# A change to a kernel

A Trainium2 kernel in raw Bass. Each change is traced through the code before it is run; then its result is given, and at the end why.

## The inputs

From the reference program:

~~~python
kernel_name = 'mk_prb_d2_jaxref_r8_7fa0b8'
~~~

The reference program's inputs, by name, type and shape:

~~~text
L0_attn_x: float32 [8, 512, 128]
L0_attn_Wk: float32 [128, 128]
L0_attn_Wq: float32 [128, 128]
L0_attn_Wv: float32 [128, 128]
L0_attn_Wo: float32 [128, 128]
L0_attn_bo: float32 [128]
L0_attn_kln_w: float32 [8]
L0_attn_kln_b: float32 [8]
L0_attn_qln_w: float32 [8]
L0_attn_qln_b: float32 [8]
L0_ffn_norm_gamma: float32 [128]
L0_ffn_slot_norm_gamma: float32 [128]
L0_ffn_slot_embeds: float32 [8, 64, 128]
L0_ffn_w1: float32 [8, 128, 512]
L0_ffn_b1: float32 [8, 512]
L0_ffn_w2: float32 [8, 512, 128]
L0_ffn_b2: float32 [8, 128]
L1_attn_w_q12: float32 [128, 256]
L1_attn_w_k12: float32 [128, 256]
L1_attn_w_v: float32 [128, 128]
L1_attn_lambda_q1: float32 [128]
L1_attn_lambda_k1: float32 [128]
L1_attn_lambda_q2: float32 [128]
L1_attn_lambda_k2: float32 [128]
L1_ffn_ln1_weight: float32 [128]
L1_ffn_ln1_bias: float32 [128]
L1_ffn_ln2_weight: float32 [128]
L1_ffn_ln2_bias: float32 [128]
L1_ffn_qkv_weight: float32 [256, 128]
L1_ffn_proj_weight: float32 [128, 128]
L1_ffn_router_weight: float32 [128, 8]
L1_ffn_moe_w1: float32 [8, 128, 512]
L1_ffn_moe_w2: float32 [8, 512, 128]
~~~

## The kernel

This version passes the check below. Parts that the changes do not touch are left out, as marked.

~~~python
from contextlib import ExitStack
import concourse.bass as bass
from concourse import mybir
ALU = mybir.AluOpType
ACT = mybir.ActivationFunctionType
F32 = mybir.dt.float32
F32R = mybir.dt.float32r
BF16 = mybir.dt.bfloat16
X = mybir.AxisListType.X
P = 128
B, T, D = 8, 512, 128
NT = T // P
TILES = B * NT
H, HD = 16, 8
# ... lines 15 to 21 left out
class Chain:
    def __init__(self, eng, sem):
        self.eng, self.sem, self.start, self.n, self.it, self.per = eng, sem, 0, 0, 0, 0
    def loop(self, it, per):
        self.start, self.n, self.it, self.per = self.start + self.n, 0, it, per
    def end_loop(self, times):
        assert self.n == self.per, (self.n, self.per)
        self.start, self.n, self.it, self.per = self.start + times * self.per, 0, 0, 0
    def link(self, ins):
        self.n += 1
        ins.then_inc(self.sem, 1)
        self.eng.wait_ge(self.sem, self.it * self.per + (self.start + self.n))
def at(half, par, per, n):
    return half * (2 * per) + (par * per + n)
# ... lines 36 to 56 stand in the diff
NDM = len(DMISC)
DBEFORE = {name: n + 1 for n, name in enumerate(DMISC)}
DBEFORE.update({name: DMISC.index(name) + 2 for name in ("Y", "T0", "T1", "T2", "T3")})
SEEN = ((0, 3, 4, 7), (1, 2, 5, 6))
def build(nc, x_in, wqkv_in, wo_in, bo_in, qlnw_in, qlnb_in, klnw_in, klnb_in, gam_in, sgam_in, slots_in,
# ... lines 62 to 64 left out
    with ctx:
        def sb(name, shape, dt=F32, at=None):
            return (at or ctx).enter_context(nc.sbuf_tensor(name, shape, dt))
        def sem(name):
            return ctx.enter_context(nc.semaphore(name))
        pair01 = [ctx.enter_context(nc.psum_tensor(f"banks{i}", [P, 2, 512], F32)) for i in range(4)]
        bank = [pair01[i // 2][:, i % 2, :] for i in range(8)]
        banks2 = [pair01[i][:] for i in range(3)]
        x = sb("x", [P, TILES, D])
        ident = sb("ident", [P, P])
# ... lines 75 to 78 left out
        wo = sb("wo", [P, D])
# ... lines 80 to 108 left out
        identb = Bm("identb", [P, P], BF16)
        mask_q, mask_k = Bm("mask_q", [P, P], BF16), Bm("mask_k", [P, P], BF16)
# ... lines 111 to 113 left out
        qs, ks = Bm("qs", [P, 2, NT, H * SL], F32R), Bm("ks", [P, 2, NT, H * SL], F32R)
        vp = Bm("vp", [P, 2, NT, H * SL])
        kt_ = Bm("kt", [P, 2, T], F32R)
        kp = Bm("kp", [P, NG, G, T], F32R)
        qt1, qt2 = Bm("qt1", [P, 2, T], F32R), Bm("qt2", [P, 2, T], F32R)
        mneg = Bm("mneg", [P, 2, NT, G])
        pt = Bm("pt", [P, 2, G, T])
        ot = Bm("ot", [P, 2, T])
        orc = Bm("orc", [P, NT, G])
        atok = Bm("atok", [P, NT, D])
        aT = Bm("aT", [P, T])
        B_in, B_const = sem("B_ln_in"), sem("B_constants")
        B_qk, B_bo = sem("B_qk_split"), sem("B_bo_added")
        B_mf, B_me = sem("B_misc_full"), sem("B_misc_empty")
        B_kp = [sem(f"B_kp{i}") for i in range(NG)]
        B_s1, B_mx, B_m = sem("B_scores_q"), sem("B_max"), sem("B_max_in_q")
# ... lines 130 to 142 stand in the diff
        gam, sgam = C("gam", [P, D]), C("sgam", [P, D])
        se, sn = C("se", [P, 4, D]), C("sn", [P, 4, D])
        sns = C("sns", [P, 4, 3])
        snT = C("snT", [P, ES])
        xf = C("xf", [P, TILES])
        xfa = C("xfa", [P, 3, TILES])
# ... lines 149 to 198 left out
        qk = D1("qk", [P, 4, T])
# ... lines 200 to 254 left out
        def _(sp):
# ... lines 256 to 259 left out
            sp.dma_start(wo[:], wo_in).then_inc(s_w, 16)
# ... lines 261 to 288 left out
                    sp.dma_start(cst[:, par, :, :].rearrange("p m n -> p (m n)"),
                                 comb_dram[bass.ds(hb * 2 + par, 1)].squeeze(0)).then_inc(C_st[par], 16)
            sp.wait_ge(C_os, TILES + 4)
# ... lines 292 to 305 stand in the diff
            sp.dma_start(wr[:], wr_in).then_inc(D_in, 16)
            sp.dma_start(wqkv1[:], wqkv1_in).then_inc(D_in, 16)
            sp.dma_start(wqk[:, 0:2 * D], wq12_in).then_inc(D_in, 16)
# ... lines 309 to 320 left out
            sp.wait_ge(G_ys, EXP * TILES + 4)
# ... lines 322 to 324 left out
        def _(pool):
# ... lines 326 to 331 left out
            pool.wait_ge(C_os, TILES + 4)
# ... lines 333 to 341 left out
            own.link(g.memset(vp[:], 0.0))
            g.memset(ks[:].bitcast(F32).rearrange("p a t (h s) -> p (a t h) s", s=SL)[:, :, 3 * HD:3 * HD + 2], 1.0)
            own.link(g.memset(vp[:].rearrange("p a t (h s) -> p (a t h) s", s=SL)[:, :, HD:HD + 1], 1.0))
            g.memset(kp[:].bitcast(F32), 0.0).then_inc(B_const, 1)
            pool.wait_ge(B_in, 16 * 4)
            for n in range(2):
                own.link(g.tensor_scalar(lnw[:, n * H:(n + 1) * H, :], ln8[:, n:n + 1, :].broadcast_to([P, H, HD]),
                                         float(HD) ** -0.5 if n == 0 else 1.0, 0.0, ALU.mult, ALU.add))
                own.link(g.tensor_scalar(lnb[:, n * H:(n + 1) * H, :], ln8[:, 2 + n:3 + n, :].broadcast_to([P, H, HD]),
                                         float(HD) ** -0.5 if n == 0 else 1.0, 0.0, ALU.mult, ALU.add))
            pool.wait_ge(B_const, 1)
            pool.sem_inc(B_done, 2)
            with pool.Fori(0, B // 2) as hb:
                own.loop(hb, 2 * NT * 3)
                for par in range(2):
                    pool.wait_ge(B_done, at(hb, par, 1, 1))
                    for t in range(NT):
                        i = hb * (2 * NT) + (par * NT + t)
                        src = qkv[:, bass.ds(i, 1), 0:2 * D].squeeze(1).rearrange("p (h c) -> p h c", c=HD)
                        q_ = qs[:, par, t, :].rearrange("p (h s) -> p h s", s=SL)
                        k_ = ks[:, par, t, :].rearrange("p (h s) -> p h s", s=SL)
                        own.link(g.tensor_tensor(n1[:], src, rst8[:, bass.ds(i, 1), :].squeeze(1).unsqueeze(2)
                                                 .broadcast_to([P, 2 * H, HD]), ALU.mult))
                        own.link(g.tensor_tensor(n1[:], n1[:], lnw[:], ALU.mult))
                        g.tensor_tensor(qn[:], n1[:], lnb[:], ALU.add)
                        for dst, h0 in ((q_[:, :, 0:2 * HD].rearrange("p h (a c) -> p h a c", a=2), 0),
                                        (k_[:, :, :].rearrange("p h (a c) -> p h a c", a=4)[:, :, 0:3:2, :], H)):
                            g.tensor_tensor(dst, n1[:, h0:h0 + H, :].unsqueeze(2).broadcast_to([P, H, 2, HD]),
                                                   lnb[:, h0:h0 + H, :].unsqueeze(2).broadcast_to([P, H, 2, HD]),
                                                   ALU.add)
                        g.memset(q_[:, :, 3 * HD:3 * HD + 2].bitcast(F32), 0.0)
                        own.link(g.tensor_copy(vp[:, par, t, :].rearrange("p (h s) -> p h s", s=SL)[:, :, 0:HD],
                                      qkv[:, bass.ds(i, 1), 2 * D:3 * D].squeeze(1).rearrange("p (h c) -> p h c", c=HD)))
                        g.tensor_tensor(q_[:, :, 2 * HD:3 * HD], qn[:, 0:H, :], q_[:, :, 0:HD].bitcast(F32), ALU.subtract)
                        g.tensor_tensor(k_[:, :, HD:2 * HD], qn[:, H:2 * H, :], k_[:, :, 0:HD].bitcast(F32),
                                        ALU.subtract).then_inc(B_qk, 1)
# ... lines 378 to 383 stand in the diff
            pool.sem_inc(D_pv, 8)
            pool.sem_inc(D_sr, 4)
            pool.sem_inc(D_gr, 4)
            with pool.Fori(0, NT) as j:
                for par in range(2):
# ... lines 389 to 402 left out
                    g.tensor_tensor(sc[:].rearrange("p n t h -> p n t h"), sc[:],
                                    smx[:].unsqueeze(2).broadcast_to([P, 4, S1, H]), ALU.subtract).then_inc(D_sub, 1)
# ... lines 405 to 430 left out
            with pool.Fori(0, B // 2) as hb:
                for par in range(2):
                    pool.wait_ge(F_xf, at(hb, par, 1, 1) + 2)
                    pool.sem_inc(turns, 1)
                    g.tensor_copy(xfT[:, bass.ds(hb * (2 * T) + par * T, T)], xfs[:, par, :]).then_inc(F_cp, 1)
        @block.vector
        def _(dve):
# ... lines 438 to 443 left out
            v.tensor_tensor(w8, w8, wsum[:].unsqueeze(2).broadcast_to([P, 2 * H, HD]), ALU.add).then_inc(A_wc, 1)
# ... lines 445 to 474 left out
            v.reciprocal(rst8[:], rst8[:]).then_inc(A_done, 1)
# ... lines 476 to 532 left out
            v.reciprocal(crs[:], csum[:]).then_inc(C_crs, 1)
            dve.sem_inc(C_pp, 2)
            with dve.Fori(0, EXP // 2) as pr:
                for par in range(2):
# ... lines 537 to 539 left out
                    v.tensor_scalar(pair[:, :, par * SLOTS:(par + 1) * SLOTS],
                                    bank[4 + par][:].rearrange("p (b s) -> p b s", b=B),
                                    b2[:, bass.ds(pr * 2 + par, 1)], None, ALU.add).then_inc(C_es, 1)
            dve.wait_ge(C_crs, 1)
            with dve.Fori(0, B // 2) as hb:
                for par in range(2):
                    for t in range(NT):
                        i = hb * (2 * NT) + (par * NT + t)
                        xi = x[:, bass.ds(i, 1), :].squeeze(1)
# ... lines 549 to 594 stand in the diff
                own.link(ins)
                for i in range(8):
                    ins = v.bn_aggr(st[:, 8 * c + i, :], bn6[:, i, :])
# ... lines 598 to 600 left out
            own.link(v.reciprocal(rstd[:], sd[:]))
# ... lines 602 to 615 left out
            with dve.Fori(0, B // 2) as hb:
                own.loop(hb, 2 * (NT * 2 + NT * 3 + 3))
                for par in range(2):
                    def norm_tiles():
                        dve.wait_ge(D_done, at(hb, par, 1, 1))
                        for t in range(NT):
# ... lines 622 to 628 left out
                            v.tensor_tensor(ly[:, par, t, :], ly[:, par, t, :], ln1b[:], ALU.add).then_inc(D_ly, 1)
                    def dve_max2(u):
                        dve.wait_ge(D_sf, at(hb, par, 8, u + 1))
                        v.tensor_reduce(dmx[:, u % 4:u % 4 + 1], bank[2 + u % 4][:], X, ALU.max).then_inc(D_mx, 1)
# ... lines 633 to 644 left out
                    def turned_d(t):
                        dve.wait_ge(D_mf, at(hb, par, NDM, DMISC.index(f"T{t}") + 1))
# ... lines 647 to 664 left out
            with dve.Fori(0, NT) as j:
                own.loop(j, 2 * 5)
                for par in range(2):
                    off = 0
                    for n, s_ in enumerate(SEEN[par]):
# ... lines 670 to 677 left out
                        last = v.tensor_reduce(sc[:, n, 0:s_ + 1, :],
# ... lines 679 to 687 left out
                    for n, s_ in enumerate(SEEN[par]):
                        w = (s_ + 1) * P
                        dve.wait_ge(D_pv, at(j, par, 8, 2 * n + 2) + 8)
                        last = v.tensor_reduce(gun[:, n, :], prodv[:, off:off + w].rearrange("p (t c) -> p c t", c=P),
# ... lines 692 to 695 left out
                    for n, s_ in enumerate(SEEN[par]):
                        last = v.tensor_tensor(ao[:, bass.ds(j + s_ * NT, 1), :].rearrange("p a (h c) -> p (a h) c", c=HD),
# ... lines 698 to 712 left out
            with dve.Fori(0, B // 2) as hb:
                own.loop(hb, 2 * 4)
                for par in range(2):
# ... lines 716 to 721 left out
                    for t in range(NT):
                        last = v.bn_stats(bn6[:, t, :], ha[:, bass.ds(i0 + t, 1), :].squeeze(1))
                    own.link(last)
                    dve.sem_inc(turns, 1)
                    for t in range(NT):
                        last = v.bn_aggr(mv[:, t, :], bn6[:, t, :])
# ... lines 728 to 784 left out
            with dve.Fori(0, EXP) as e:
                with dve.Fori(0, B) as c:
                    for t in range(NT):
# ... lines 788 to 790 left out
                        v.scalar_tensor_tensor(out=xi, in0=bank[4 + t][:, 0:D],
                                               scalar=gate[:, bass.ds(i, 1), bass.ds(e, 1)].squeeze(1), in1=xi,
                                               op0=ALU.mult, op1=ALU.add).then_inc(G_ys, 1)
        @block.scalar
        def _(act):
# ... lines 796 to 801 left out
            with act.Fori(0, B) as b:
                for t in range(NT + 1):
                    if t < NT:
                        act.wait_ge(A_xTp, b * NT + (t + 1))
                        act.wait_ge(A_qp, b * NT + (t + 1))
                        a.copy(xTA[:, t % 2, :], bank[t % 2][:, 0:P]).then_inc(A_xTs, 1)
# ... lines 808 to 813 left out
            act.wait_ge(A_ss, TILES + 2)
# ... lines 815 to 819 left out
            a.copy(snT[:], bank[0][:]).then_inc(C_sns, 1)
# ... lines 821 to 823 left out
            with act.Fori(0, B // 2) as hb:
                for par in range(2):
                    def turned(k):
                        act.wait_ge(C_tp, at(hb, par, 9, k + 1) + 9)
                        src = bank[(9 * par + k) % 2][:]
                        if k == 0:
                            a.copy(xgT[:, par, :], src).then_inc(C_ta, 1)
                        else:
                            if k == 1:
                                act.wait_ge(C_cw[par], hb * 16 + 16)
                            a.copy(comb[:, par, :, (k - 1) * P:k * P],
                                   src.rearrange("p (m n) -> p m n", m=4)).then_inc(C_ta, 1)
                    def expo(u):
                        act.wait_ge(C_mx, at(hb, par, 8, u + 1))
                        act.wait_ge(C_tp, at(hb, par, 9, u + 6) if u < 4 else at(hb, par, 9, u - 2) + 9)
                        i = hb * (2 * NT) + (par * NT + u)
                        acc = csum[:, bass.ds(i, 1)] if u < 4 else esum[:, u % 4:u % 4 + 1]
                        a.activation(ec[:, u % 4, :], bank[2 + u % 4][:], ACT.Exp, bias=nmax[:, u % 4:u % 4 + 1],
                                     accum_out=acc).then_inc(C_ex, 1)
# ... lines 843 to 854 left out
                    a.copy(slotsT[:, bass.ds(hb * 2 + par, 1), :].squeeze(1), bank[6][:]).then_inc(C_ss2, 1)
            act.sem_inc(C_ep, 1)
            with act.Fori(0, EXP // 2) as pr:
# ... lines 858 to 861 left out
                        a.activation(hT[:, j, :], bank[j][:], ACT.Gelu,
                                     bias=b1[:, bass.ds(pr * (2 * NJ) + (par * NJ + j), 1)]).then_inc(C_hs, 1)
                for q in range(2):
# ... lines 865 to 909 stand in the diff
            a.activation(var2[:], var2[:], ACT.Sqrt, bias=eps[:, 0:1]).then_inc(D_sd, 1)
            act.wait_ge(D_lam, 1)
            a.activation(lms[:, 2:4], lms[:, 0:2], ACT.Exp).then_inc(D_le, 1)
            act.sem_inc(D_df, 4)
            with act.Fori(0, B // 2) as hb:
                own.loop(hb, 2 * 8)
                for par in range(2):
                    def out_of(name, dst, src):
                        act.wait_ge(D_mf, at(hb, par, NDM, DMISC.index(name) + 1))
                        a.copy(dst, src).then_inc(D_me, 1)
# ... lines 920 to 925 left out
                    for m in range(2):
                        act.wait_ge(D_mf, at(hb, par, NDM, DMISC.index(f"G{m}") + 1))
                        a.copy(q1[:, bass.ds(i0 + 2 * m, 2), :], bank[7 - m][:].rearrange("p (t c) -> p t c", c=2 * D)
                               ).then_inc(D_me, 1)
                    for u in range(8):
# ... lines 931 to 934 left out
                        else:
                            act.wait_ge(D_mf, at(hb, par, NDM, DMISC.index(f"T{u // 2 - 2}") + 1))
# ... lines 937 to 939 left out
            with act.Fori(0, NT) as j:
                for par in range(2):
                    act.wait_ge(D_sub, at(j, par, 1, 1))
                    a.activation(sc[:], sc[:], ACT.Exp, scale=float(HD) ** -0.5).then_inc(D_se, 1)
            act.wait_ge(D_sq, 1)
            a.activation(oms[:], oms[:], ACT.Sqrt, bias=eps[:, 0:1]).then_inc(D_rms, 1)
            with act.Fori(0, B // 2) as hb:
                for par in range(2):
                    act.wait_ge(F_aof, at(hb, par, 1, 1) + 2)
                    a.copy(aoT[:, par, :], bank[par][:]).then_inc(F_at, 1)
# ... lines 950 to 952 left out
            with act.Fori(0, B // 2) as hb:
                for par in range(2):
                    act.wait_ge(F_xp, at(hb, par, 1, 1) + 2)
                    act.wait_ge(F_cp, at(hb, par, 1, 1))
                    a.copy(xfs[:, par, :], bank[4 + par][:]).then_inc(F_xf, 1)
            act.wait_ge(F_d, 1)
            a.activation(r4[:], r4[:], ACT.Exp).then_inc(F_e, 1)
# ... lines 960 to 967 left out
        def _(pe):
            t_ = nc.tensor
# ... lines 970 to 973 left out
            with pe.Fori(0, B) as b:
                for t in range(NT + 1):
                    if t < NT:
                        pe.wait_ge(A_xn, b * NT + (t + 1))
                        pe.wait_ge(A_xTs, b * NT + (t + 1))
                        t_.transpose(bank[t % 2][:, 0:P], xnA[:, t, :], ident[:]).then_inc(A_xTp, 1)
# ... lines 980 to 995 left out
            with pe.Fori(0, B // 2) as hb:
                for par in range(2):
                    def turn(k, blocks):
# ... lines 999 to 1007 left out
                    def logits(u):
# ... lines 1009 to 1011 left out
                        t_.matmul(bank[2 + u % 4][:], left, right, start=True, stop=True).then_inc(C_lg, 1)
# ... lines 1013 to 1061 left out
            with pe.Fori(0, B // 2) as hb:
                for par in range(2):
                    pe.wait_ge(C_st[par], hb * 16 + 16)
                    for t in range(NT):
                        pe.wait_ge(C_os, at(hb, par, NT, t + 1))
                        for m in range(4):
                            ins = t_.matmul(bank[t][:, 0:D], cst[:, par, m, t * P:(t + 1) * P],
# ... lines 1069 to 1162 stand in the diff
            with pe.Fori(0, B // 2) as hb:
                for par in range(2):
                    def misc(name, work):
                        n = DMISC.index(name)
                        pe.wait_ge(D_me, at(hb, par, NDM, DBEFORE[name]))
                        work().then_inc(D_mf, 1)
                    def turn(bk, blocks):
                        for n, blk in enumerate(blocks):
# ... lines 1171 to 1195 left out
                    def weigh(t):
                        pe.wait_ge(D_me, at(hb, par, NDM, DMISC.index(f"T{t}") + 1) + 2)
# ... lines 1198 to 1201 left out
                    for u in range(8):
                        t, h = divmod(u, 2)
                        pe.wait_ge(D_ex, at(hb, par, 8, u + 1))
                        if u == 0:
                            pe.wait_ge(D_me, at(hb, par, NDM, DMISC.index("P3") + 1) + 2)
# ... lines 1207 to 1316 left out
~~~

## The check

Each version is built for the chip and then run in the instruction-level simulator with its race detector on. The run must end, and the outputs must be finite and agree with the reference within bounds. A version can fail by a data race, a semaphore race, a deadlock, NaN or inf, wrong values, a read of memory that it has not written, or a refusal by the build. The simulator fills memory that was never written with NaN and refuses most reads of bytes that still belong to an earlier tile.

## Change 1, to the kernel above

~~~diff
--- before.py
+++ after.py
@@ -36,21 +36,64 @@
 G = 4
 NG = H // G
 SL = 32
-def units(g):
-    for i in range(10):
-        if g < NG and i < 8:
-            yield "q", g, i
-        if 1 <= g <= NG and i >= 2:
-            yield "k", g - 1, i - 2
-def rings():
-    order = [u for g in range(NG + 1) for u in units(g)]
-    last = [order[-1 - (len(order) - 1 - r) % 3] for r in range(3)]
-    place = {}
-    for n, u in enumerate(order):
-        before = order[n - 3] if n >= 3 else last[n]
-        place[u] = (n % 3, before, n < 3)
-    return place
-RING = rings()
+AHEAD = 12.5
+PG = 2 * NG
+def item_times():
+    for g in range(PG):
+        for i in range(8):
+            yield 8 * g + i, ("q", g, i)
+            yield 8 * g + i + 11.3, ("k", g, i)
+        for kt in range(NT):
+            yield 8 * g + 2 * kt + 14.5, ("pv", g, kt)
+        yield 8 * g - 11.2, ("K", g, 0)
+        yield 8 * g - 4.8, ("Q", g, 0)
+        yield 8 * g + 9.6, ("Z", g, 0)
+        yield 8 * g + 22.4, ("O", g, 0)
+        if g % NG == NG - 1:
+            yield 8 * g + 21.5, ("D", g, 0)
+            yield 8 * g + 24.0, ("A", g, 0)
+            yield 8 * g + 28.0, ("W", g, 0)
+def round_order():
+    items, early = [], set()
+    for time, item in item_times():
+        if time < AHEAD:
+            time += 8 * PG
+            early.add(item)
+        items.append((time, item))
+    return [item for _, item in sorted(items)], early
+ORDER, EARLY = round_order()
+STREAMS = {
+    "q": [x for x in ORDER if x[0] == "q"], "k": [x for x in ORDER if x[0] == "k"],
+    "pv": [x for x in ORDER if x[0] == "pv"], "ot": [x for x in ORDER if x[0] == "pv" and x[2] == NT - 1],
+    "rows": [x for x in ORDER if x[0] == "q" and x[2] == 7],
+    "misc": [x for x in ORDER if x[0] in "KQZOAW"],
+    **{f"K{g}": [x for x in ORDER if x[0] == "K" and x[1] % NG == g] for g in range(NG)},
+}
+def passed(stream, it, ahead, kind, g, i):
+    item = (kind, g % PG, i)
+    names = STREAMS[stream]
+    back = ahead + g // PG - (item in EARLY)
+    return it * len(names) + ((2 + back) * len(names) + names.index(item) + 1)
+UNITS = [x for x in ORDER if x[0] in "qk"]
+def unit_before(item):
+    n = UNITS.index(item)
+    if n >= 3:
+        return n % 3, UNITS[n - 3], False
+    return n, UNITS[-1 - (len(UNITS) - 1 - n) % 3], True
+class Skip:
+    def __init__(self, eng, sem, stream, times=1):
+        self.eng, self.sem, self.names, self.times = eng, sem, STREAMS[stream], times
+        self.past(-len(self.names))
+    def past(self, given):
+        n = given
+        while n < len(self.names) and (n < 0 or self.names[n] not in EARLY):
+            n += 1
+        if n > given:
+            if given > 0:
+                self.eng.wait_ge(self.sem, self.times * (len(self.names) + given))
+            self.eng.sem_inc(self.sem, self.times * (n - given))
+    def after(self, item):
+        self.past(self.names.index(item) + 1)
 LAMBDA_INIT = 0.8
 DSCALE = float(D) ** -0.25
 DMISC = ["Y", "L", "P0", "P1", "P2", "P3", "V", "G0", "G1", "T0", "T1", "T2", "T3", "O"]
@@ -130,13 +173,7 @@
         B_s2, B_ex = sem("B_scores_k"), sem("B_exp")
         B_pv, B_ot = sem("B_pv"), sem("B_o_in_sbuf")
         B_done = sem("B_batch_done")
-        MISC = ["K0", "Q0", "K1", "Q1"]
-        for g_ in range(1, 6):
-            MISC += [f"Z{g_ - 1}"] if g_ <= 4 else []
-            MISC += [f"O{g_ - 2}"] if g_ >= 2 else []
-            MISC += [f"K{g_ + 1}", f"Q{g_ + 1}"] if g_ <= 2 else []
-        MISC += ["A", "W"]
-        NM = len(MISC)
+        B_end = sem("B_over")
         memB.close()
         memC = ctx.enter_context(ExitStack())
         C = lambda name, shape, dt=F32: sb("C_" + name, shape, dt, at=memC)
@@ -292,14 +329,26 @@
             for n, w in enumerate((qlnw_in, klnw_in, qlnb_in, klnb_in)):
                 sp.dma_start(ln8[:, n, :], w.partition_broadcast(P)).then_inc(B_in, 16)
             sp.wait_ge(B_const, 1)
-            with sp.Fori(0, B) as b:
-                for g in range(NG):
-                    sp.wait_ge(B_me, b * NM + (MISC.index(f"K{g}") + 2))
+            def spread_keys(it, first):
+                skips = [Skip(sp, B_kp[g], f"K{g}", 64) for g in range(NG)] if first else None
+                for item in STREAMS["misc"]:
+                    kind, g, _ = item
+                    if kind != "K" or (first and item not in EARLY):
+                        continue
+                    sp.wait_ge(B_me, passed("misc", it, item in EARLY, kind, g, 0))
                     for r in range(G):
                         rows = slice(SL * r, SL * r + SL)
-                        sp.dma_start(kp[rows, g, r, :].bitcast(F32), kt_[rows, g % 2, :].bitcast(F32)).then_inc(B_kp[g], 16)
-            sp.wait_ge(B_me, NM * B + 1)
-            sp.wait_ge(B_done, B + 2)
+                        sp.dma_start(kp[rows, g % NG, r, :].bitcast(F32), kt_[rows, g % 2, :].bitcast(F32)
+                                     ).then_inc(B_kp[g % NG], 16)
+                    if first:
+                        skips[g % NG].after(item)
+            spread_keys(-1, True)
+            with sp.Fori(0, B // 2) as it:
+                spread_keys(it, False)
+            for g in range(NG):
+                sp.wait_ge(B_kp[g], 64 * 2 * (B // 2 + 2))
+            sp.sem_inc(B_end, 1)
+            sp.wait_ge(B_end, 5)
             for dst, src in ((ln1w, ln1w_in), (ln1b, ln1b_in), (ln2w, ln2w_in), (ln2b, ln2b_in)):
                 sp.dma_start(dst[:], src.partition_broadcast(P)).then_inc(D_in, 16)
             sp.dma_start(wproj[:], wproj_in).then_inc(D_in, 16)
@@ -378,6 +427,10 @@
                     xb = x[:, bass.ds(hb * (2 * NT) + par * NT, NT), :]
                     g.tensor_tensor(xb, xb, bo[:].unsqueeze(1).broadcast_to([P, NT, D]), ALU.add).then_inc(B_bo, 1)
             own.end_loop(B // 2)
+            pool.wait_ge(B_done, B + 2)
+            pool.sem_inc(B_qk, 2 * NT)
+            pool.sem_inc(B_end, 1)
+            pool.wait_ge(B_end, 5)
             pool.wait_ge(D_sd, 1)
             own.link(g.memset(sc[:], NEG))
             pool.wait_ge(D_me, NDM * B + 2)
@@ -549,46 +602,60 @@
                         dve.wait_ge(C_op, at(hb, par, NT, t + 1) + 2 * NT)
                         v.scalar_tensor_tensor(out=xi, in0=bank[t][:, 0:D], scalar=crs[:, bass.ds(i, 1)], in1=xi,
                                                op0=ALU.mult, op1=ALU.add).then_inc(C_os, 1)
-            with dve.Fori(0, B // 2) as hb:
-                own.loop(hb, 2 * NG * 3)
-                for par in range(2):
-                    def dve_max_q(g, i):
-                        qt, hp = divmod(i, 2)
-                        dve.wait_ge(B_s1, at(hb, par, 8 * NG, 8 * g + i + 1))
-                        ring = RING["q", g, i][0]
-                        src = banks2[ring][:, :, 0:(qt + 1) * P]
-                        ins = v.tensor_reduce(mneg[:, g % 2, qt, 2 * hp:2 * hp + 2], src, X, ALU.max, negate=True)
-                        ins.then_inc(B_mx, 1)
-                    def dve_m_rows(g):
-                        dve.wait_ge(B_mx, at(hb, par, 8 * NG, 8 * g + 8))
-                        rows = qs[:, par, :, :].rearrange("p t (h s) -> p t h s", s=SL)[:, :, G * g:G * g + G, :]
-                        own.link(v.tensor_copy(rows[:, :, :, 3 * HD], mneg[:, g % 2, :, :]))
-                        v.tensor_tensor(rows[:, :, :, 3 * HD + 1], mneg[:, g % 2, :, :],
-                                        rows[:, :, :, 3 * HD].bitcast(F32), ALU.subtract).then_inc(B_m, 1)
-                    def normalise(g):
-                        dve.wait_ge(B_mf, at(hb, par, NM, MISC.index(f"O{g}") + 1))
-                        o = bank[6][:].rearrange("p (t h s) -> p t h s", t=NT, h=G)
-                        own.link(v.reciprocal(orc[:], o[:, :, :, HD]))
-                        if g == 0:
-                            dve.wait_ge(B_mf, at(hb, par, NM, 0) + 1)
-                        own.link(v.tensor_tensor(
-                            atok[:, :, g * G * HD:(g + 1) * G * HD].rearrange("p t (h c) -> p t h c", c=HD),
-                            o[:, :, :, 0:HD], orc[:].unsqueeze(3).broadcast_to([P, NT, G, HD]), ALU.mult))
-                        dve.sem_inc(B_me, 1)
-                    for g in range(NG + 2):
-                        for i in range(8):
-                            if g < NG:
-                                dve_max_q(g, i)
-                            if i == 3 and g >= 2:
-                                normalise(g - 2)
-                        if g < NG:
-                            dve_m_rows(g)
-                    dve.wait_ge(B_mf, at(hb, par, NM, NM))
-                    dve.wait_ge(B_bo, at(hb, par, 1, 1))
-                    xb = x[:, bass.ds(hb * (2 * NT) + par * NT, NT), :].rearrange("p t d -> p (t d)")
+            def dve_round(it, first):
+                skips = {"q": Skip(dve, B_mx, "q"), "rows": Skip(dve, B_m, "rows")} if first else None
+                def max_q(item):
+                    _, g, i = item
+                    qt, hp = divmod(i, 2)
+                    dve.wait_ge(B_s1, passed("q", it, item in EARLY, "q", g, i))
+                    v.tensor_reduce(mneg[:, g % 2, qt, 2 * hp:2 * hp + 2], banks2[unit_before(item)[0]][:, :, 0:(qt + 1) * P],
+                                    X, ALU.max, negate=True).then_inc(B_mx, 1)
+                def max_rows(item):
+                    _, g, i = item
+                    dve.wait_ge(B_mx, passed("q", it, item in EARLY, "q", g, i))
+                    rows = qs[:, g // NG, :, :].rearrange("p t (h s) -> p t h s", s=SL)[:, :, G * (g % NG):G * (g % NG) + G, :]
+                    own.link(v.tensor_copy(rows[:, :, :, 3 * HD], mneg[:, g % 2, :, :]))
+                    v.tensor_tensor(rows[:, :, :, 3 * HD + 1], mneg[:, g % 2, :, :],
+                                    rows[:, :, :, 3 * HD].bitcast(F32), ALU.subtract).then_inc(B_m, 1)
+                def normalise(g):
+                    dve.wait_ge(B_mf, passed("misc", it, False, "O", g, 0))
+                    o = bank[6][:].rearrange("p (t h s) -> p t h s", t=NT, h=G)
+                    own.link(v.reciprocal(orc[:], o[:, :, :, HD]))
+                    if g % NG == 0:
+                        dve.wait_ge(B_mf, passed("misc", it, False, "A", g - 1, 0))
+                    c0 = (g % NG) * G * HD
+                    own.link(v.tensor_tensor(
+                        atok[:, :, c0:c0 + G * HD].rearrange("p t (h c) -> p t h c", c=HD),
+                        o[:, :, :, 0:HD], orc[:].unsqueeze(3).broadcast_to([P, NT, G, HD]), ALU.mult))
+                    dve.sem_inc(B_me, 1)
+                def residual(g):
+                    dve.wait_ge(B_mf, passed("misc", it, False, "W", g, 0))
+                    dve.wait_ge(B_bo, at(it, g // NG, 1, 1))
+                    xb = x[:, bass.ds(it * (2 * NT) + (g // NG) * NT, NT), :].rearrange("p t d -> p (t d)")
                     v.tensor_tensor(xb, bank[6][:], xb, ALU.add).then_inc(B_me, 1)
+                for item in ORDER:
+                    kind, g, i = item
+                    if first and item not in EARLY:
+                        continue
+                    if kind == "q":
+                        max_q(item)
+                        if first:
+                            skips["q"].after(item)
+                        if i == 7:
+                            max_rows(item)
+                            if first:
+                                skips["rows"].after(item)
+                    elif kind == "O":
+                        normalise(g)
+                    elif kind == "W":
+                        residual(g)
+            dve_round(-1, True)
+            with dve.Fori(0, B // 2) as it:
+                own.loop(it, PG * 3)
+                dve_round(it, False)
             own.end_loop(B // 2)
-            dve.wait_ge(B_me, NM * B + 1)
+            dve.sem_inc(B_end, 1)
+            dve.wait_ge(B_end, 5)
             for c in range(4):
                 for i in range(8):
                     ins = v.bn_stats(bn6[:, i, :], x[:, 8 * c + i, :])
@@ -865,45 +932,48 @@
                     act.wait_ge(C_pp, pr * 2 + (q + 1) + 2)
                     a.copy(eo[:, 4 * q:4 * q + 4, bass.ds(pr, 1), :].squeeze(2),
                            bank[6 + q][:].rearrange("p (b d) -> p b d", b=4)).then_inc(C_ps, 1)
-            act.sem_inc(B_pv, 2)
-            for g in range(NG):
-                act.sem_inc(B_kp[g], 64)
-            with act.Fori(0, B // 2) as hb:
-                for par in range(2):
-                    def misc(name):
-                        act.wait_ge(B_mf, at(hb, par, NM, MISC.index(name) + 1))
-                    def turned_k(g):
-                        misc(f"K{g}")
-                        act.wait_ge(B_kp[(g + 2) % NG], at(hb, par, 64, 64 if g < 2 else 128))
-                        a.copy(kt_[:, g % 2, :], bank[6][:]).then_inc(B_me, 1)
-                    def expo(g, i):
-                        kt, hp = divmod(i, 2)
-                        act.wait_ge(B_s2, at(hb, par, 8 * NG, 8 * g + i + 1))
-                        act.wait_ge(B_pv, at(hb, par, NT * NG, NT * g + kt + 1))
-                        w = T - kt * P
-                        a.activation(pt[:, kt % 2, 2 * hp:2 * hp + 2, 0:w], banks2[RING["k", g, i][0]][:, :, 0:w],
-                                     ACT.Exp).then_inc(B_ex, 1)
-                    def turned_q(name, dst):
-                        misc(name)
-                        a.copy(dst, bank[6][:]).then_inc(B_me, 1)
-                    def out_T(g):
-                        act.wait_ge(B_pv, at(hb, par, NT * NG, NT * g + NT) + 2)
-                        a.copy(ot[:, g % 2, :], bank[7][:]).then_inc(B_ot, 1)
-                    for g in range(2):
-                        turned_k(g)
-                        turned_q(f"Q{g}", qt1[:, g % 2, :])
-                    for g in range(NG + 2):
-                        for i in range(10):
-                            if i == 2 and 1 <= g <= NG:
-                                turned_q(f"Z{g - 1}", qt2[:, (g - 1) % 2, :])
-                            if i >= 2 and 1 <= g <= NG:
-                                expo(g - 1, i - 2)
-                            if i == 2 and g >= 2:
-                                out_T(g - 2)
-                            if i == 5 and 1 <= g <= 2:
-                                turned_k(g + 1)
-                                turned_q(f"Q{g + 1}", qt1[:, (g + 1) % 2, :])
-                    turned_q("A", aT[:])
+            def act_round(it, first):
+                skips = {n: Skip(act, s_, n) for n, s_ in (("k", B_ex), ("ot", B_ot), ("misc", B_me))} if first else None
+                def turned(item, dst):
+                    kind, g, _ = item
+                    act.wait_ge(B_mf, passed("misc", it, item in EARLY, kind, g, 0))
+                    if kind == "K":
+                        act.wait_ge(B_kp[(g - 2) % NG], 64 * passed(f"K{(g - 2) % NG}", it, item in EARLY, "K", g - 2, 0))
+                    a.copy(dst, bank[6][:]).then_inc(B_me, 1)
+                def expo(item):
+                    _, g, i = item
+                    kt, hp = divmod(i, 2)
+                    act.wait_ge(B_s2, passed("k", it, item in EARLY, "k", g, i))
+                    g2, kt2 = (g, kt - 2) if kt >= 2 else (g - 1, kt + 2)
+                    act.wait_ge(B_pv, passed("pv", it, item in EARLY, "pv", g2, kt2))
+                    w = T - kt * P
+                    a.activation(pt[:, kt % 2, 2 * hp:2 * hp + 2, 0:w], banks2[unit_before(item)[0]][:, :, 0:w],
+                                 ACT.Exp).then_inc(B_ex, 1)
+                def out_T(item):
+                    _, g, kt = item
+                    act.wait_ge(B_pv, passed("pv", it, item in EARLY, "pv", g, kt))
+                    a.copy(ot[:, g % 2, :], bank[7][:]).then_inc(B_ot, 1)
+                for item in ORDER:
+                    kind, g, i = item
+                    if first and item not in EARLY:
+                        continue
+                    if kind == "k":
+                        expo(item)
+                        if first:
+                            skips["k"].after(item)
+                    elif kind == "pv" and i == NT - 1:
+                        out_T(item)
+                        if first:
+                            skips["ot"].after(item)
+                    elif kind in ("K", "Q", "Z", "A"):
+                        turned(item, {"K": kt_[:, g % 2, :], "Q": qt1[:, g % 2, :], "Z": qt2[:, g % 2, :], "A": aT[:]}[kind])
+                        if first:
+                            skips["misc"].after(item)
+            act_round(-1, True)
+            with act.Fori(0, B // 2) as it:
+                act_round(it, False)
+            act.sem_inc(B_end, 1)
+            act.wait_ge(B_end, 5)
             act.wait_ge(D_var, 1)
             a.activation(sd[:], sd[:], ACT.Sqrt, bias=eps[:, 0:1]).then_inc(D_sd, 1)
             act.wait_ge(D_var, 2)
@@ -1069,94 +1139,98 @@
                                             eo[:, bass.ds(hb * 2 + par, 1), m, :].squeeze(1), start=(m == 0),
                                             stop=(m == 3))
                         ins.then_inc(C_op, 1)
-            pe.sem_inc(B_ex, 8 * NG)
-            pe.sem_inc(B_me, 1)
-            pe.sem_inc(B_ot, 1)
+            def pe_round(it, first):
+                skips = {n: Skip(pe, s_, n) for n, s_ in (("q", B_s1), ("k", B_s2), ("pv", B_pv), ("misc", B_mf))
+                         } if first else None
+                def free_banks(item):
+                    ring, (kind, g, i), earlier = unit_before(item)
+                    names = STREAMS[kind]
+                    pe.wait_ge(B_mx if kind == "q" else B_ex,
+                               it * len(names) + ((1 if earlier else 2) * len(names) + names.index((kind, g, i)) + 1))
+                    return ring
+                def scores_q(item):
+                    _, g, i = item
+                    qt, hp = divmod(i, 2)
+                    ring = free_banks(item)
+                    if i == 0:
+                        pe.wait_ge(B_me, passed("misc", it, item in EARLY, "Q", g, 0))
+                        pe.wait_ge(B_kp[g % NG], 64 * passed(f"K{g % NG}", it, item in EARLY, "K", g, 0))
+                    for h in range(2):
+                        dst = banks2[ring][:, h, 0:(qt + 1) * P]
+                        t_.matmul(dst, qt1[:, g % 2, qt * P:(qt + 1) * P], kp[:, g % NG, 2 * hp + h, 0:(qt + 1) * P],
+                                  start=True, stop=False)
+                        ins = t_.matmul(banks2[ring][:, h, qt * P:(qt + 1) * P], identb[:], mask_q[:],
+                                        start=False, stop=True)
+                    ins.then_inc(B_s1, 1)
+                def scores_k(item):
+                    _, g, i = item
+                    kt, hp = divmod(i, 2)
+                    ring = free_banks(item)
+                    if i == 0:
+                        pe.wait_ge(B_me, passed("misc", it, item in EARLY, "Z", g, 0))
+                    for h in range(2):
+                        dst = banks2[ring][:, h, 0:T - kt * P]
+                        t_.matmul(dst, kp[:, g % NG, 2 * hp + h, kt * P:(kt + 1) * P], qt2[:, g % 2, kt * P:T],
+                                  start=True, stop=False)
+                        ins = t_.matmul(banks2[ring][:, h, 0:P], identb[:], mask_k[:], start=False, stop=True)
+                    ins.then_inc(B_s2, 1)
+                def weigh_values(item):
+                    _, g, kt = item
+                    pe.wait_ge(B_ex, passed("k", it, item in EARLY, "k", g, 2 * kt + 1))
+                    if kt == 0:
+                        pe.wait_ge(B_ot, passed("ot", it, item in EARLY, "pv", g - 1, NT - 1))
+                    for r in range(G):
+                        h = G * (g % NG) + r
+                        ins = t_.matmul(bank[7][SL * r:SL * r + SL, kt * P:T],
+                                        vp[:, g // NG, kt, SL * h:SL * h + SL],
+                                        pt[:, kt % 2, r, 0:T - kt * P], start=(kt == 0), stop=(kt == NT - 1))
+                    ins.then_inc(B_pv, 1)
+                def through_bank_6(item):
+                    kind, g, _ = item
+                    names = STREAMS["misc"]
+                    pe.wait_ge(B_me, it * len(names) + (2 * len(names) + names.index(item)))
+                    c0 = (g % NG) * P
+                    if kind == "K":
+                        if g % NG == 0:
+                            pe.wait_ge(B_qk, it * (2 * NT) + (2 * (item in EARLY) + g // NG + 1) * NT)
+                        blocks = [ks[:, g // NG, t, c0:c0 + P].bitcast(F32) for t in range(NT)]
+                    elif kind in "QZ":
+                        if kind == "Z":
+                            pe.wait_ge(B_m, passed("rows", it, item in EARLY, "q", g, 7))
+                        blocks = [qs[:, g // NG, t, c0:c0 + P].bitcast(F32) for t in range(NT)]
+                    elif kind == "O":
+                        pe.wait_ge(B_ot, passed("ot", it, item in EARLY, "pv", g, NT - 1))
+                        blocks = [ot[:, g % 2, t * P:(t + 1) * P] for t in range(NT)]
+                    elif kind == "A":
+                        blocks = [atok[:, t, :] for t in range(NT)]
+                    for t in range(NT):
+                        dst = bank[6][:, t * P:(t + 1) * P]
+                        if kind == "W":
+                            ins = t_.matmul(dst, aT[:, t * P:(t + 1) * P], wo[:], start=True, stop=True)
+                        else:
+                            ins = t_.transpose(dst, blocks[t], ident[:])
+                    ins.then_inc(B_mf, 1)
+                for item in ORDER:
+                    kind, g, i = item
+                    if first and item not in EARLY:
+                        continue
+                    if kind == "q":
+                        scores_q(item)
+                    elif kind == "k":
+                        scores_k(item)
+                    elif kind == "pv":
+                        weigh_values(item)
+                    elif kind == "D":
+                        pe.sem_inc(B_done, 1)
+                    else:
+                        through_bank_6(item)
+                    if first and kind != "D":
+                        skips["misc" if kind in "KQZOAW" else kind].after(item)
             pe.wait_ge(B_const, 1)
-            with pe.Fori(0, B // 2) as hb:
-                for par in range(2):
-                    def misc(name, blocks, turn=True):
-                        pe.wait_ge(B_me, at(hb, par, NM, MISC.index(name) + 1))
-                        for n, blk in enumerate(blocks):
-                            ins = t_.transpose(bank[6][:, n * P:(n + 1) * P], blk, ident[:])
-                        ins.then_inc(B_mf, 1)
-                    def token_blocks(src, g):
-                        return [src[:, par, t, g * P:(g + 1) * P].bitcast(F32) for t in range(NT)]
-                    def free_ring(unit):
-                        ring, (kind, g, i), across = RING[unit]
-                        n = 8 * g + i + 1
-                        if across:
-                            assert kind == "k"
-                            pe.wait_ge(B_ex, at(hb, par, 8 * NG, n))
-                        elif kind == "k":
-                            pe.wait_ge(B_ex, at(hb, par, 8 * NG, n) + 8 * NG)
-                        else:
-                            pe.wait_ge(B_mx, at(hb, par, 8 * NG, n))
-                        return ring
-                    def scores_q(g, i):
-                        qt, hp = divmod(i, 2)
-                        ring = free_ring(("q", g, i))
-                        if i == 0:
-                            pe.wait_ge(B_me, at(hb, par, NM, MISC.index(f"Q{g}") + 1) + 1)
-                            pe.wait_ge(B_kp[g], at(hb, par, 64, 64) + 64)
-                        for h in range(2):
-                            dst = banks2[ring][:, h, 0:(qt + 1) * P]
-                            t_.matmul(dst, qt1[:, g % 2, qt * P:(qt + 1) * P], kp[:, g, 2 * hp + h, 0:(qt + 1) * P],
-                                      start=True, stop=False)
-                            ins = t_.matmul(banks2[ring][:, h, qt * P:(qt + 1) * P], identb[:], mask_q[:],
-                                            start=False, stop=True)
-                        ins.then_inc(B_s1, 1)
-                    def scores_k(g, i):
-                        kt, hp = divmod(i, 2)
-                        ring = free_ring(("k", g, i))
-                        if i == 0:
-                            pe.wait_ge(B_me, at(hb, par, NM, MISC.index(f"Z{g}") + 1) + 1)
-                        for h in range(2):
-                            dst = banks2[ring][:, h, 0:T - kt * P]
-                            t_.matmul(dst, kp[:, g, 2 * hp + h, kt * P:(kt + 1) * P], qt2[:, g % 2, kt * P:T],
-                                      start=True, stop=False)
-                            ins = t_.matmul(banks2[ring][:, h, 0:P], identb[:], mask_k[:], start=False, stop=True)
-                        ins.then_inc(B_s2, 1)
-                    def weigh_values(g, kt):
-                        pe.wait_ge(B_ex, at(hb, par, 8 * NG, 8 * g + 2 * kt + 2) + 8 * NG)
-                        if kt == 0:
-                            pe.wait_ge(B_ot, at(hb, par, NG, g + 1))
-                        for r in range(G):
-                            h = G * g + r
-                            ins = t_.matmul(bank[7][SL * r:SL * r + SL, kt * P:T], vp[:, par, kt, SL * h:SL * h + SL],
-                                            pt[:, kt % 2, r, 0:T - kt * P], start=(kt == 0), stop=(kt == NT - 1))
-                        ins.then_inc(B_pv, 1)
-                    pe.wait_ge(B_qk, at(hb, par, NT, NT))
-                    for g in range(2):
-                        misc(f"K{g}", token_blocks(ks, g))
-                        misc(f"Q{g}", token_blocks(qs, g))
-                    for g in range(NG + 2):
-                        for i in range(10):
-                            if g < NG and i < 8:
-                                scores_q(g, i)
-                            if i == 1 and 1 <= g <= NG:
-                                pe.wait_ge(B_m, at(hb, par, NG, g))
-                                misc(f"Z{g - 1}", token_blocks(qs, g - 1))
-                            if i >= 2 and 1 <= g <= NG:
-                                scores_k(g - 1, i - 2)
-                            if i == 2 and g >= 2:
-                                weigh_values(g - 2, NT - 1)
-                            if i == 4 and g >= 2:
-                                pe.wait_ge(B_ot, at(hb, par, NG, g - 1) + 1)
-                                misc(f"O{g - 2}", [ot[:, g % 2, t * P:(t + 1) * P] for t in range(NT)])
-                            if i == 5 and 1 <= g <= 2:
-                                misc(f"K{g + 1}", token_blocks(ks, g + 1))
-                                misc(f"Q{g + 1}", token_blocks(qs, g + 1))
-                            if i in (5, 7, 9) and 1 <= g <= NG:
-                                weigh_values(g - 1, (i - 5) // 2)
-                    misc("A", [atok[:, t, :] for t in range(NT)])
-                    pe.wait_ge(B_me, at(hb, par, NM, NM) )
-                    for t in range(NT):
-                        ins = t_.matmul(bank[6][:, t * P:(t + 1) * P], aT[:, t * P:(t + 1) * P], wo[:],
-                                        start=True, stop=True)
-                    ins.then_inc(B_mf, 1)
-                    pe.sem_inc(B_done, 1)
-            pe.wait_ge(B_me, NM * B + 1)
+            pe_round(-1, True)
+            with pe.Fori(0, B // 2) as it:
+                pe_round(it, False)
+            pe.sem_inc(B_end, 1)
             pe.wait_ge(D_in, 16 * 14)
             pe.sem_inc(D_me, 2)
             pe.sem_inc(D_ex, 4)
~~~

### Trace

1. Hunks in diff order.
 - Module top: `units`/`rings`/`RING` go. `item_times`, `round_order`, `ORDER`, `EARLY`, `STREAMS`, `passed`, `unit_before` and `Skip` come, with `PG = 8` groups (two batches) per round.
 - Semaphores: `MISC`/`NM` go, `B_end` comes.
 - SP: `kp` DMAs follow `spread_keys(it, first)`; waits on `B_me` and `B_kp`, increment of `B_kp`, new tail on `B_end`.
 - Pool: after its loop, `wait_ge(B_done, B + 2)`, then `sem_inc(B_qk, 2 * NT)` and `B_end`.
 - DVE: `dve_round` touches `mneg`, `qs` rows, `orc`, `atok`, `x`, the ring banks 0-5 and bank 6; increments `B_mx`, `B_m`, `B_me`.
 - ACT: `act_round` touches `kt_`, `qt1`, `qt2`, `aT`, `pt`, `ot`, banks 0-7; increments `B_me`, `B_ex`, `B_ot`.
 - PE: `pe_round` increments `B_s1`, `B_s2`, `B_pv`, `B_mf`, `B_done`; the tail's wait on `B_me` becomes an increment of `B_end`.

2. Which items are early? The rule is `time < AHEAD` (12.5), then `time += 8 * PG` (64).
 - K at 8g-11.2: K0 -11.2, K1 -3.2, K2 4.8 are early and land at 52.8, 60.8, 68.8. K3 at 12.8 is not.
 - Q at 8g-4.8: Q0, Q1, Q2 are early (59.2, 67.2, 75.2). Z0 at 9.6 is early (73.6).
 - q units at times 0 to 12 are early (64 to 76); k(0,0) and k(0,1) become 75.3 and 76.3.
 - D at 45.5 (g=3) and 77.5 (g=7); neither is early. O7 is 78.4, A7 80, W7 84.
 So the prologue (`it = -1`) does K0, Q0, K1 and so on, and each trip does the next round's early items.

3. Does the `Skip` arithmetic agree with `passed`? Item n of a stream in round `it` should bring the count to (it+2)·len + n + 1. `past(-len)` adds len plus the leading non-early items. For stream K0 the names are [K4, K0]: SP first adds 64·3 = 192, K0's four DMAs bring 256 = 64·4, and round 0 starts at 2·len. For K3, [K3, K7], nothing is early and 256 is added at once. After four rounds each holds 256 + 4·128 = 768, which equals `64 * 2 * (B // 2 + 2)` = 768. When a skip follows an early item, `if given > 0` waits for the exact total first, so the increments do not mix.

4. Does `passed` name the right round? A non-early reader of an early item has back = -1, the round before. An early reader of an early item has back = 0, the same pass. For ACT's K0, g-2 = -2 maps to K6 with back = 1 - 1 - 0 = 0; in the prologue this is 64·(2+0+1) = 192, which the skip of [K6, K2] supplies.

5. Slot reuse. `kp[g % NG]`: the last reader k(g-4,7) is at 8g-13.7, K(g) at 8g-11.2. The Trainium skill says matmuls complete in program order, so the `B_mf` increment on K(g)'s last transpose covers that reader, and ACT's copy and SP's wait follow it. `qt1[g % 2]`: q(g-2,7) at 8g-9 precedes Q(g) at 8g-4.8. `qt2`: k(g-2,7) at 8g+2.3 precedes Z(g) at 8g+9.6. `kt_` is held by the `B_kp` wait for K(g-2). These close.

6. Does the new `B_qk` wait in `through_bank_6` ever lack an increment? The line is `pe.wait_ge(B_qk, it * (2 * NT) + (2 * (item in EARLY) + g // NG + 1) * NT)`, for K0 and K4.
 - Prologue, K0: -8 + 3·4 = 4, Pool's batch 0. Good.
 - it = 0, K4: 0 + 2·4 = 8, batch 1. K0 early: 0 + 3·4 = 12, batch 2.
 - it = 1, K0 early: 8 + 12 = 20, batch 4.
 - it = 3, K4: 24 + 8 = 32, the last real batch. K0 early: 24 + 12 = 36, a batch that does not exist.
 Pool's loop gives B·NT = 32. The extra increments come from `pool.sem_inc(B_qk, 2 * NT)`, which raises it to 40.

7. When does Pool reach that line? Just before it stands `pool.wait_ge(B_done, B + 2)`, that is 10. `B_done` starts at 2 from `pool.sem_inc(B_done, 2)`; PE adds one per D item. In the prologue D is skipped as not early. Rounds 0 to 2 add 6, making 8. In round 3, D3 at 45.5 makes 9. The tenth is D7 at 77.5. K0's early item in the same round stands at 52.8, before D7, and PE's stream is in order.
 So at it = 3 PE stops at K0 with `B_qk` = 32 < 36. Pool stands at `B_done` = 9 < 10. D7 is behind K0 on PE, and the 8 units of `B_qk` are behind D7. Neither can move.

8. Could another increment break the cycle? The printed `B_done` increments are Pool's 2 and PE's D. The removed SP wait `sp.wait_ge(B_done, B + 2)` shows that 10 was the total of eight batches plus 2, so no hidden source is implied. `B_qk` is incremented by Pool's last `tensor_tensor` of each tile and by the line in step 6. The earlier rounds do progress: at it = 2 K0 needs 28, batch 6, for which Pool needs `B_done` 7; two plus four D's plus D3 of round 2 makes 7, before K0. The pattern needs one D fewer than the final wait asks for.

9. Is D safe against pv(g,3)? pv(3,3) at 44.5 reads `vp[0,3]`; D3 at 45.5 is `pe.sem_inc(B_done, 1)`. Between them stand K7 (waits on Q6's copy), q(5,5) (waits on `B_ex` of k(4,0)) and k(4,2) (waits on `B_mx` of the q unit at 44). None implies pv(3,3) is complete; the wait on `B_ot` comes only with O3 at 46.4. The Trainium skill warns that a sequencer-only increment can fire while a matmul is in flight, and Pool later writes `vp[0,3]`. Pool first runs its ops on three tiles, so the bytes would hardly meet in time. Whether the detector reports this depends on how it treats a bare `sem_inc`, which no printed line settles.

10. Tail. DVE's `B_end` increment follows the residual without waiting for it, and `bn_stats` then reads `x`. The first eight read tiles 0-7, written earlier, and `own.link(ins)` precedes tiles 28-31. PE's last matmul is covered by DVE's wait for W7. This closes, but the run does not reach it.

11. Weighing: the cycle of steps 6 and 7 is certain on every schedule, in the last trip. The unordered `vp` read of step 9 would come earlier but is only possible. The forecast is a hang with PE on `B_qk` ≥ 36 and Pool on `B_done` ≥ 10, and SP, ACT and DVE stalled behind them.

Verdict before the run: it deadlocks (chance of passing: 4 in 100).

### Result

The version failed with a data race.

~~~text
PsumBankConflict: PSUM bank conflict (core 0): DVE READ(banks0) and the earlier PE WRITE(banks0) both use PSUM bank 0, partitions 0-31, and nothing orders them: the earlier instruction is PE instruction #702 and engine DVE is only synchronized with PE instructions through #692.
Prior Instruction I-5604 :  PE Matmult out=[dt.float32@banks0_set+128:[[1024, 128], [1, 128]]] in=[dt.bfloat16@B_mask_q_set:[[128, 128], [1, 128]], dt.bfloat16@B_identb_set:[[128, 128], [1, 128]]] start_tensor_calc=False stop_tensor_calc=True tile_size=(128, 128) tile_position=(0, 0) 
Current Instruction I-1761 : DVE TensorReduce wait:S[B_scores_q]>=116 out=[dt.float32@B_mneg_set:[[32, 128], [1, 2]]] in=[dt.float32@banks0_set:[[1024, 128], [512, 2], [1, 128]]] op=AluOpType.max axis=AxisListType.X negate=True  update:S[B_max]++1
~~~

## Trying a fix

DVE's reduce, waiting for `B_scores_q` >= 116, is prologue q(0,0): 64 + 51 + 1. PE write #702 at `banks0` +128 is the first mask matmul of q(0,3): #692 ends q(0,0), then come eight matmuls for q(0,1) and q(0,2), then #701 and #702. Among `UNITS`, q(0,0) is 102 and q(0,3) is 108, both ring 0. `unit_before` names 105, k(6,6), which the prologue skips and ACT's opening `Skip` already counts. The new `free_banks` thus waits for nothing. It must wait for the last early unit of that ring. The rounds run every unit, so they need no change. The patch also mends the hang of steps 6 and 7, with `B + 1`, and the open `vp` read of step 9, with a `B_pv` wait.

~~~diff
--- before.py
+++ after.py
@@ -428,5 +428,5 @@
                     g.tensor_tensor(xb, xb, bo[:].unsqueeze(1).broadcast_to([P, NT, D]), ALU.add).then_inc(B_bo, 1)
             own.end_loop(B // 2)
-            pool.wait_ge(B_done, B + 2)
+            pool.wait_ge(B_done, B + 1)
             pool.sem_inc(B_qk, 2 * NT)
             pool.sem_inc(B_end, 1)
@@ -1144,5 +1144,9 @@
                          } if first else None
                 def free_banks(item):
-                    ring, (kind, g, i), earlier = unit_before(item)
+                    ring, before, earlier = unit_before(item)
+                    if first:
+                        ran = [u for u in UNITS[ring:UNITS.index(item):3] if u in EARLY]
+                        before = ran[-1] if ran else before
+                    kind, g, i = before
                     names = STREAMS[kind]
                     pe.wait_ge(B_mx if kind == "q" else B_ex,
@@ -1222,4 +1226,5 @@
                         weigh_values(item)
                     elif kind == "D":
+                        pe.wait_ge(B_pv, passed("pv", it, False, "pv", g, NT - 1))
                         pe.sem_inc(B_done, 1)
                     else:
~~~

q(0,3) now waits for `B_mx` 116, which DVE reaches only after its read. In the last trip D3 brings `B_done` to 9, so Pool raises `B_qk` to 40 before K0 needs 36; K4's wait for 32 already lies behind D3 on PE. The `B_pv` wait counts PE's own finished matmuls and cannot block. The remaining risk is a further fault in the tail, where `B_end` replaced completion waits, or in left-out lines. Chance of passing: 66 in 100.

The patched version passed the check.

The pass bears out the ring repair, which is a cure: the ten early q units from `q(0,3)` to `q(1,4)` now wait for real readers. The forecast's "K4's wait for 32 already lies behind D3 on PE" reverses the order: K4, at 20.8, comes before D3, at 45.5. The hang and `vp` hunks were not run alone, so neither is proven, and nothing was run on a chip. The `B_pv` wait holds PE at each D until the matmuls of `pv(g,3)` have finished; the prologue stays.

## Why change 1 failed

The rule comes from the code: `free_banks` must wait for the last unit that really used the pair of banks. A credited item has read nothing, so a wait that its credit satisfies protects nothing, unless the credit itself was sent only after a wait or an explicit drain that covers the last real user.

In the kernel before the change every unit in `RING` runs in each batch, so its predecessor is real. Only the first three units of the first batch wait on the credit of `pe.sem_inc(B_ex, 8 * NG)`, and no unit has used the banks before them.

A run on a chip could go wrong as well. The Trainium skill's PSUM page has a matmul write meeting a VectorE read in one bank and quadrant raise an error and return wrong data. A later read would find overwritten scores.

The trace in hindsight. Step 5 is where the race was missed. It treats slot reuse for `kp`, `qt1`, `qt2` and `kt_`, then says "These close"; banks 0-5 are absent. Step 9 does use the predecessors that `free_banks` waits for, for `q(5,5)` and `k(4,2)` in a full round, where they are real, but no step applies `unit_before` to the prologue. Step 3's arithmetic holds, but it checks totals only and does not ask which waits a credited item satisfies. Listing the prologue's units with `n % 3` and `UNITS[n - 3]` would have shown a skipped `k` as predecessor.

Steps 6 to 8 recount correctly, so the hang follows from the printed lines, but no run reached it: the race in the prologue comes first, and step 11 thus forecast the wrong failure. The patched version lacks it, because Pool now needs only `B + 1`. It lacks step 9's suspicion too, because a `B_pv` wait, on a count that a matmul raises, now stands before D's increment; whether the detector would have reported that one stays open.

To carry over. When a software-pipelined loop gains a prologue that credits skipped items on semaphores, list the items that really run there. Check that each wait which frees a PSUM bank or another reused buffer can pass only after its last real user, if there is one, is done.
